# A change to a kernel

A Trainium2 kernel in raw Bass. Each change is traced through the code before it is run; then its result is given, and at the end why.

## The inputs

From the reference program:

~~~python
kernel_name = 'mk_conv_attn_hybrid_d2_conv_nchw128_a9adb0'
~~~

The reference program's inputs, by name, type and shape:

~~~text
x: float32 [2, 128, 48, 48]
L0_conv_Wx: float32 [128, 128]
L0_conv_bx: float32 [128]
L0_conv_Wp: float32 [128, 128]
L0_conv_bp: float32 [128]
L0_conv_f_conv_w: float32 [64, 4]
L0_conv_f_conv_b: float32 [64]
L0_conv_f_Wd: float32 [64, 64]
L0_conv_f_bd: float32 [64]
L0_conv_f_WB: float32 [64, 64]
L0_conv_f_WC: float32 [64, 64]
L0_conv_f_Alog: float32 [64, 64]
L0_conv_f_D: float32 [64]
L0_conv_r_conv_w: float32 [64, 4]
L0_conv_r_conv_b: float32 [64]
L0_conv_r_Wd: float32 [64, 64]
L0_conv_r_bd: float32 [64]
L0_conv_r_WB: float32 [64, 64]
L0_conv_r_WC: float32 [64, 64]
L0_conv_r_Alog: float32 [64, 64]
L0_conv_r_D: float32 [64]
L1_attn_w_qkv: float32 [128, 3072]
L1_attn_w_out: float32 [1024, 128]
L1_attn_b_out: float32 [128]
L1_ffn_router_w: float32 [128, 8]
L1_ffn_router_b: float32 [8]
L1_ffn_expert_w: float32 [8, 128, 128]
L1_ffn_expert_b: float32 [8, 128]
~~~

## The kernel

This version passes the check below. Parts that the changes do not touch are left out, as marked.

~~~python
from contextlib import ExitStack
import concourse.bass as bass
from concourse import mybir
ALU = mybir.AluOpType
ACT = mybir.ActivationFunctionType
AX = mybir.AxisListType
F32 = mybir.dt.float32
F16 = mybir.dt.float16
BF16 = mybir.dt.bfloat16
ds = bass.ds
P = 128
NB = 2
L = 48 * 48
NT = L // P
TT = NB * NT
W = 384
NC = L // W
D2 = P // 2
NS = 64
TAPS = 4
NG = 4
GS = NS // NG
NPAIR = NS // 2
H = 8
E = 8
SCALE = float(P) ** -0.5
BANK = 512
class Mem:
    def __init__(self, nc, ctx):
        self.nc, self.ctx = nc, ctx
    def sb(self, name, shape, dt=F32):
        return self.ctx.enter_context(self.nc.sbuf_tensor(name, shape, dt))
    def ps(self, name, shape, dt=F32):
        return self.ctx.enter_context(self.nc.psum_tensor(name, shape, dt))
    def sem(self, name):
        return self.ctx.enter_context(self.nc.semaphore(name))
def load_phase(nc, m, dram, sbuf):
    loaded = m.sem("loaded")
    n = len(sbuf)
    with nc.Block() as block:
        @block.sync
        def _(sp):
            for name in sbuf:
                sp.dma_start(sbuf[name][:], dram[name]).then_inc(loaded, 16)
            sp.wait_ge(loaded, 16 * n)
def stem_phase(nc, m, s):
    xin, u, xt, delta, dx = s["xin"], s["u"], s["xt"], s["delta"], s["dx"]
    par, ident = s["par"], s["ident"]
    bx, cb, bd, dd = (par[:, k:k + 1] for k in (0, 1, 2, 3))
    taps = [par[:, 4 + k:5 + k] for k in range(TAPS)]
    xg = delta
    stats = m.sb("gn_stats", [P, NB, NC, 6])
# ... lines 53 to 57 left out
    eps = m.sb("gn_eps", [P, 1])
    gps = m.ps("gn_ps", [P, BANK])
    proj = m.ps("proj_ps", [P, 4, BANK])
    dve = m.sem("stem_dve")
    stats_in = m.sem("moments_ready")
    group_ps = m.sem("group_ready")
    var_in = m.sem("gvar_ready")
    std_in = m.sem("gstd_ready")
    xg_in = m.sem("xg_ready")
    u_ps = m.sem("u_ps_ready")
    u_in = m.sem("u_ready")
    v_in = m.sem("conv_ready")
    e_in = m.sem("silu_exp_ready")
    xt_in = m.sem("xt_ready")
    z_ps = m.sem("z_ps_ready")
    z_abs = m.sem("z_abs_ready")
    z_used = m.sem("z_ps_used")
    z_exp = m.sem("z_exp_ready")
    u1_in = m.sem("one_plus_exp_ready")
    ln_in = m.sem("ln_ready")
    const_in = m.sem("stem_const")
    with nc.Block() as block:
        @block.vector
        def _(v):
            count = 0
            def link(ins):
                nonlocal count
                count += 1
                ins.then_inc(dve, 1)
                v.wait_ge(dve, count)
            nc.vector.memset(eps[:], 1e-5).then_inc(const_in, 1)
            nc.vector.memset(u[:, :, 0:TAPS - 1], 0.0)
            nc.vector.memset(s["state"][:], 0.0)
            for b in range(NB):
                for c in range(NC):
                    last = nc.vector.bn_stats(stats[:, b, c, :], xin[:, b, c * W:(c + 1) * W])
            link(last)
            for b in range(NB):
                last = nc.vector.bn_aggr(mv[:, b, :], stats[:, b, :, :])
            link(last)
            nc.vector.tensor_copy(moments[:, :, 0], mv[:, :, 0])
            link(nc.vector.tensor_tensor(moments[:, :, 1], mv[:, :, 0], mv[:, :, 0], ALU.mult))
            nc.vector.tensor_tensor(moments[:, :, 1], moments[:, :, 1], mv[:, :, 1],
                                    ALU.add).then_inc(stats_in, 1)
            v.wait_ge(group_ps, 1)
            link(nc.vector.tensor_copy(group[:], gps[:, 0:2 * NB].rearrange("p (b k) -> p b k", b=NB)))
            link(nc.vector.tensor_tensor(gvar[:], group[:, :, 0], group[:, :, 0], ALU.mult))
            nc.vector.tensor_tensor(gvar[:], group[:, :, 1], gvar[:], ALU.subtract).then_inc(var_in, 1)
            v.wait_ge(std_in, 1)
            link(nc.vector.reciprocal(rstd[:], gvar[:]))
            for b in range(NB):
                nc.vector.tensor_scalar(xg[:, b, :], xin[:, b, :], group[:, b, 0:1], rstd[:, b:b + 1],
                                        ALU.subtract, ALU.mult).then_inc(xg_in, 1)
            for b in range(NB):
                v.wait_ge(u_in, 2 * NC * (b + 1))
                link(nc.vector.tensor_scalar(xt[:, b, :], u[:, b, 0:L], taps[0], cb, ALU.mult, ALU.add))
                for k in range(1, TAPS):
                    ins = nc.vector.scalar_tensor_tensor(out=xt[:, b, :], in0=u[:, b, k:k + L], scalar=taps[k],
                                                         in1=xt[:, b, :], op0=ALU.mult, op1=ALU.add)
                    if k < TAPS - 1:
                        link(ins)
                ins.then_inc(v_in, 1)
            for b in range(NB):
                v.wait_ge(e_in, b + 1)
                link(nc.vector.tensor_scalar(dx[:, b, :], dx[:, b, :], 1.0, None, ALU.add))
                link(nc.vector.reciprocal(dx[:, b, :], dx[:, b, :]))
                nc.vector.tensor_tensor(xt[:, b, :], xt[:, b, :], dx[:, b, :], ALU.mult).then_inc(xt_in, 1)
            for b in range(NB):
                v.wait_ge(z_exp, b + 1)
                scr = s["scratch"][:, b, :]
                link(nc.vector.tensor_scalar(scr, dx[:, b, :], 1.0, None, ALU.add))
                nc.vector.scalar_tensor_tensor(out=dx[:, b, :], in0=scr, scalar=1.0, in1=dx[:, b, :],
                                               op0=ALU.subtract, op1=ALU.subtract).then_inc(u1_in, 1)
                v.wait_ge(u1_in, b + 1)
                link(nc.vector.tensor_tensor(delta[:, b, :], delta[:, b, :], dx[:, b, :], ALU.subtract))
                v.wait_ge(ln_in, b + 1)
                link(nc.vector.tensor_tensor(delta[:, b, :], delta[:, b, :], scr, ALU.add))
                link(nc.vector.tensor_tensor(dx[:, b, :], delta[:, b, :], xt[:, b, :], ALU.mult))
        @block.tensor
        def _(pe):
            pe.wait_ge(stats_in, 1)
            nc.tensor.matmul(gps[:, 0:2 * NB], s["gavg"][:], moments[:].rearrange("p b k -> p (b k)"),
                             start=True, stop=True).then_inc(group_ps, 1)
            for b in range(NB):
                pe.wait_ge(xg_in, b + 1)
                for c in range(NC):
                    k = b * NC + c
                    if k >= 4:
                        pe.wait_ge(u_in, 2 * (k - 3))
                    nc.tensor.matmul(proj[:, k % 4, 0:W], s["wxT"][:], xg[:, b, c * W:(c + 1) * W],
                                     start=True, stop=True).then_inc(u_ps, 1)
            for b in range(NB):
                pe.wait_ge(xt_in, b + 1)
                for c in range(NC):
                    k = b * NC + c
                    if k < 4:
                        pe.wait_ge(u_in, 2 * NB * NC)
                    else:
                        pe.wait_ge(z_used, k - 3)
                    nc.tensor.matmul(proj[:, k % 4, 0:W], s["wd"][:], xt[:, b, c * W:(c + 1) * W],
                                     start=True, stop=True).then_inc(z_ps, 1)
        @block.scalar
        def _(act):
            act.wait_ge(const_in, 1)
            act.wait_ge(var_in, 1)
            nc.scalar.activation(gvar[:], gvar[:], ACT.Sqrt, bias=eps[:]).then_inc(std_in, 1)
            for b in range(NB):
                for c in range(NC):
                    k = b * NC + c
                    act.wait_ge(u_ps, k + 1)
                    lo = TAPS - 1 + c * W
                    nc.scalar.activation(u[0:D2, b, lo:lo + W], proj[0:D2, k % 4, 0:W], ACT.Identity,
                                         bias=bx[0:D2]).then_inc(u_in, 1)
                    hi = TAPS - 1 + L - 1 - c * W
                    nc.scalar.activation(u[D2:P, b, hi - W + 1:hi + 1][:, ::-1], proj[D2:P, k % 4, 0:W],
                                         ACT.Identity, bias=bx[D2:P]).then_inc(u_in, 1)
            for b in range(NB):
                act.wait_ge(v_in, b + 1)
                nc.scalar.activation(dx[:, b, :], xt[:, b, :], ACT.Exp, scale=-1.0).then_inc(e_in, 1)
            for b in range(NB):
                act.wait_ge(xt_in, b + 1)
                for c in range(NC):
                    k = b * NC + c
                    act.wait_ge(z_ps, k + 1)
                    cols = slice(c * W, (c + 1) * W)
                    nc.scalar.activation(dx[:, b, cols], proj[:, k % 4, 0:W], ACT.Abs,
                                         bias=bd).then_inc(z_abs, 1)
                    nc.scalar.activation(delta[:, b, cols], proj[:, k % 4, 0:W], ACT.Relu,
                                         bias=bd).then_inc(z_used, 1)
                act.wait_ge(z_abs, NC * (b + 1))
                nc.scalar.activation(dx[:, b, :], dx[:, b, :], ACT.Exp, scale=-1.0).then_inc(z_exp, 1)
            for b in range(NB):
                act.wait_ge(u1_in, b + 1)
                nc.scalar.activation(s["scratch"][:, b, :], s["scratch"][:, b, :], ACT.Ln).then_inc(ln_in, 1)
            nc.scalar.activation(s["alog"][:], s["alog"][:], ACT.Exp).then_inc(const_in, 1)
            act.wait_ge(const_in, 2)
            nc.scalar.mul(s["aneg"][:], s["alog"][:], -1.0)
        @block.gpsimd
        def _(pool):
            nc.gpsimd.tensor_scalar(s["dd"][:], ident[:], dd, None, ALU.mult)
            nc.gpsimd.tensor_copy(s["sel"][:], s["sel32"][:])
def split_phase(nc, m, s, b):
    xt, parts = s["xt"], s["parts"]
    ps = m.ps(f"bc_ps{b}", [P, 4, 2, BANK])
    rest = m.sb(f"bc_rest{b}", [P, 4, 2, W])
    ps_ready = m.sem(f"bc_ps_ready{b}")
# ... lines 204 to 206 left out
    third = m.sem(f"third_part{b}")
    jobs = [(g, c) for g in range(2 * NG) for c in range(0, NC, 2)]
    def out(g, c, rows):
        return parts[rows, g, c * W:(c + 2) * W].rearrange("p (j w) -> p j w", j=2)
    with nc.Block() as block:
        @block.tensor
        def _(pe):
            for k, (g, c) in enumerate(jobs):
                if k >= 4:
                    pe.wait_ge(rest_in, k - 3)
                for j in range(2):
                    mm = nc.tensor.matmul(ps[:, k % 4, j, 0:W], s["bcw"][:, g, :],
                                          xt[:, b, (c + j) * W:(c + j + 1) * W], start=True, stop=True)
                mm.then_inc(ps_ready, 1)
        @block.scalar
        def _(act):
            for k, (g, c) in enumerate(jobs):
                act.wait_ge(ps_ready, k + 1)
                nc.scalar.copy(out(g, c, slice(0, P)), ps[:, k % 4, :, 0:W]).then_inc(first, 1)
                if k >= 1:
                    g1, c1 = jobs[k - 1]
                    act.wait_ge(rest_in, k)
                    nc.scalar.copy(out(g1, c1, slice(D2, P)), rest[D2:P, (k - 1) % 4]).then_inc(second, 1)
            act.wait_ge(rest_in, len(jobs))
            nc.scalar.copy(out(*jobs[-1], slice(D2, P)), rest[D2:P, (len(jobs) - 1) % 4]).then_inc(second, 1)
        @block.vector
        def _(v):
            for k, (g, c) in enumerate(jobs):
                v.wait_ge(first, k + 1)
                if k >= 4:
                    v.wait_ge(third, k - 3)
                nc.vector.tensor_tensor(rest[D2:P, k % 4], ps[D2:P, k % 4, :, 0:W], out(g, c, slice(D2, P)),
                                        ALU.subtract).then_inc(rest_in, 1)
        @block.gpsimd
        def _(pool):
            rows = slice(96, P)
            for k, (g, c) in enumerate(jobs):
                pool.wait_ge(second, k + 1)
                nc.gpsimd.tensor_tensor(out(g, c, rows), rest[rows, k % 4], out(g, c, rows),
                                        ALU.subtract).then_inc(third, 1)
def scan_phase(nc, m, s, b):
    xt, delta, dx, u = s["xt"], s["delta"], s["dx"], s["u"]
    parts, sel, aneg, state = s["parts"], s["sel"], s["aneg"], s["state"]
    bps = m.ps(f"b_ps{b}", [P, 2, BANK])
    cps = m.ps(f"c_ps{b}", [P, 2, BANK])
    da = m.ps(f"da_ps{b}", [P, 2, BANK])
    yps = m.ps(f"y_ps{b}", [P, BANK])
    dbx = m.sb(f"dbx{b}", [P, 2, 2, W])
    hh = m.sb(f"h{b}", [P, 2, 2, W])
    csb = m.sb(f"c_sb{b}", [P, 2, 2, W])
    prod = m.sb(f"ch{b}", [P, 2, 2, W])
    names = ("b_ready", "c_ready", "c_copied", "da_ready", "dbx_ready", "scanned", "prod_ready",
             "state_saved", "summed", "y_taken")
    (b_ready, c_ready, c_copied, da_ready, dbx_ready, scanned, prod_ready,
     state_saved, summed, y_taken) = (m.sem(f"{n}{b}") for n in names)
    last_pair = NC * NPAIR - 1
    def pairs(engine, step):
        for c in range(NC):
            head = 1 if c else 3
            for q in range(head):
                step(c, q, q % 2, c * NPAIR + q)
            with engine.Fori(head // 2, NPAIR // 2 - 1) as k:
                q = 2 * k + 1
                step(c, q, 1, c * NPAIR + q)
                step(c, q + 1, 0, c * NPAIR + q + 1)
            step(c, NPAIR - 1, 1, c * NPAIR + NPAIR - 1)
    with nc.Block() as block:
        @block.tensor
        def _(pe):
            def broadcast(c, q, n):
                for base, ps, used, ready in ((0, bps, dbx_ready, b_ready), (NG, cps, c_copied, c_ready)):
                    if isinstance(n, int):
                        if n >= 1:
                            pe.wait_ge(used, n)
                        g, i = q // (GS // 2), q % (GS // 2)
                        rhs = parts[:, base + g, c * W:(c + 1) * W]
                        lhs = [sel[:, (2 * i + j) * P:(2 * i + j + 1) * P] for j in range(2)]
                    else:
                        pe.wait_ge(used, n)
                        g, i = q // (GS // 2), q % (GS // 2)
                        flat = parts[:].rearrange("p g l -> p (g l)")
                        rhs = flat[:, ds(g * L + (base * L + c * W), W)]
                        lhs = [sel[:, ds(i * (2 * P) + j * P, P)] for j in range(2)]
                    for j in range(2):
                        mm = nc.tensor.matmul(ps[:, j, 0:W], lhs[j], rhs, start=True, stop=True)
                    mm.then_inc(ready, 1)
            def add(par, n, closes=False):
                pe.wait_ge(prod_ready, n + 1)
                for j in range(2):
                    mm = nc.tensor.matmul(yps[:, 0:W], s["ident"][:], prod[:, par, j, :],
                                          start=False, stop=closes and j == 1)
                mm.then_inc(summed, 1)
            def step(c, q, par, n):
                first = isinstance(q, int) and q == 0
                last = isinstance(q, int) and q == NPAIR - 1
                if not last:
                    broadcast(c, q + 1, n + 1)
                elif n < last_pair:
                    broadcast(c + 1, 0, n + 1)
                if first:
                    if c >= 1:
                        add(1 - par, n - 1, closes=True)
                        pe.wait_ge(y_taken, 2 * c)
                    nc.tensor.matmul(yps[:, 0:W], s["dd"][:], xt[:, b, c * W:(c + 1) * W],
                                     start=True, stop=False)
                else:
                    add(1 - par, n - 1)
            broadcast(0, 0, 0)
            pairs(pe, step)
            add(1, last_pair, closes=True)
        @block.scalar
        def _(act):
            def take_y(c):
                act.wait_ge(summed, (c + 1) * NPAIR)
                lo, hi = TAPS - 1 + c * W, TAPS - 1 + L - 1 - c * W
                nc.scalar.copy(u[0:D2, b, lo:lo + W], yps[0:D2, 0:W]).then_inc(y_taken, 1)
                nc.scalar.copy(u[D2:P, b, hi - W + 1:hi + 1][:, ::-1], yps[D2:P, 0:W]).then_inc(y_taken, 1)
            def step(c, q, par, n):
                early = isinstance(n, int) and n < 1
                for j in range(2):
                    if not early:
                        act.wait_ge(scanned, 2 * n - 1 + j)
                    nc.scalar.activation(da[:, j, 0:W], delta[:, b, c * W:(c + 1) * W], ACT.Exp,
                                         scale=aneg[:, 2 * q + j:2 * q + j + 1] if isinstance(q, int)
                                         else aneg[:, ds(2 * q + j, 1)]).then_inc(da_ready, 1)
                act.wait_ge(c_ready, n + 1)
                if not (isinstance(n, int) and n < 2):
                    act.wait_ge(prod_ready, n - 1)
                nc.scalar.copy(csb[:, par], cps[:, :, 0:W]).then_inc(c_copied, 1)
                if c >= 1 and isinstance(q, int) and q == 0:
                    take_y(c - 1)
            pairs(act, step)
            take_y(NC - 1)
        @block.vector
        def _(v):
            def step(c, q, par, n):
                v.wait_ge(b_ready, n + 1)
                dxc = dx[:, b, c * W:(c + 1) * W].rearrange("p (o w) -> p o w", o=1).broadcast_to([P, 2, W])
                nc.vector.tensor_tensor(dbx[:, par], bps[:, :, 0:W], dxc, ALU.mult).then_inc(dbx_ready, 1)
                if not (isinstance(n, int) and n < 2):
                    v.wait_ge(state_saved, n - 1)
                v.wait_ge(dbx_ready, n + 1)
                for j in range(2):
                    v.wait_ge(da_ready, 2 * n + 1 + j)
                    initial = state[:, 2 * q + j:2 * q + j + 1] if isinstance(q, int) else \
                        state[:, ds(2 * q + j, 1)]
                    nc.vector.tensor_tensor_scan(hh[:, par, j, :], da[:, j, 0:W], dbx[:, par, j, :],
                                                 initial if c else 0.0, ALU.mult,
                                                 ALU.add).then_inc(scanned, 1)
            pairs(v, step)
        @block.gpsimd
        def _(pool):
            def step(c, q, par, n):
                pool.wait_ge(scanned, 2 * n + 2)
                pool.wait_ge(c_copied, n + 1)
                if not (isinstance(n, int) and n < 2):
                    pool.wait_ge(summed, n - 1)
                nc.gpsimd.tensor_tensor(prod[:, par], hh[:, par], csb[:, par], ALU.mult).then_inc(prod_ready, 1)
                keep = state[:, 2 * q:2 * q + 2] if isinstance(q, int) else state[:, ds(2 * q, 2)]
                nc.gpsimd.tensor_copy(keep, hh[:, par, :, W - 1]).then_inc(state_saved, 1)
            pairs(pool, step)
def token_phase(nc, m, s):
    t, u, xin, ident = s["t"], s["u"], s["xin"], s["ident"]
    tok_hi, tok_lo, xT_hi, xT_lo = s["tok_hi"], s["tok_lo"], s["xT_hi"], s["xT_lo"]
    tps = m.ps("t_ps", [P, 2, 4, P])
    xps = m.ps("xh_ps", [P, 2, 4, P])
    stats = m.sb("ln1_stats", [P, TT, 6])
    mv = m.sb("ln1_mv", [P, TT, 2])
# ... lines 375 to 390 left out
    NQ = TT // 4
    with nc.Block() as block:
        @block.tensor
        def _(pe):
            for k in range(NQ):
                if k >= 2:
                    pe.wait_ge(t_in, k - 1)
                for r in range(4):
                    b, i = divmod(4 * k + r, NT)
                    lo = TAPS - 1 + i * P
                    nc.tensor.matmul(tps[:, k % 2, r, :], u[:, b, lo:lo + P], s["wpT"][:],
                                     start=True, stop=False)
                    mm = nc.tensor.matmul(tps[:, k % 2, r, :], xin[:, b, i * P:(i + 1) * P], ident[:],
                                          start=False, stop=True)
                mm.then_inc(t_ps, 1)
            pe.wait_ge(ones_in, 1)
            for k in range(NQ):
                if k >= 2:
                    pe.wait_ge(xlo, k - 1)
                for r in range(4):
                    mm = nc.tensor.transpose(xps[:, k % 2, r, :], xh[:, 4 * k + r, :], ident[:])
                mm.then_inc(x_ps, 1)
        @block.vector
        def _(v):
            nc.vector.memset(eps[:], 1e-5)
            for k in range(NQ):
                v.wait_ge(t_ps, k + 1)
                bp = s["rows"][:, 0:P].rearrange("p (o c) -> p o c", o=1).broadcast_to([P, 4, P])
                nc.vector.tensor_tensor(t[:, 4 * k:4 * k + 4, :], tps[:, k % 2], bp, ALU.add).then_inc(t_in, 1)
            v.wait_ge(t_in, NQ)
            for k in range(TT):
                last = nc.vector.bn_stats(stats[:, k, :], t[:, k, :])
            last.then_inc(st, 1)
            v.wait_ge(st, 1)
            for k in range(TT):
                last = nc.vector.bn_aggr(mv[:, k, :], stats[:, k, :])
            last.then_inc(mv_in, 1)
            v.wait_ge(std_in, 1)
            nc.vector.reciprocal(rstd[:], std[:]).then_inc(rstd_in, 1)
            v.wait_ge(rstd_in, 1)
            for k in range(TT):
                last = nc.vector.tensor_scalar(xh[:, k, :], t[:, k, :], mv[:, k, 0:1], rstd[:, k:k + 1],
                                               ALU.subtract, ALU.mult)
            last.then_inc(xh_in, 1)
            v.wait_ge(xh_in, 1)
            nc.vector.memset(xh[:, :, 0], 1.0).then_inc(ones_in, 1)
            bo = s["rows"][:, P:2 * P].rearrange("p (o c) -> p o c", o=1).broadcast_to([P, TT, P])
            nc.vector.tensor_tensor(t[:], t[:], bo, ALU.add)
            for k in range(NQ):
                v.wait_ge(xhi, k + 1)
                cols = slice(4 * k * P, (4 * k + 4) * P)
                nc.vector.tensor_tensor(xT_lo[:, cols], xps[:, k % 2].rearrange("p r t -> p (r t)"),
                                        xT_hi[:, cols], ALU.subtract).then_inc(xlo, 1)
        @block.scalar
        def _(act):
            act.wait_ge(mv_in, 1)
            nc.scalar.activation(std[:], mv[:, :, 1], ACT.Sqrt, bias=eps[:]).then_inc(std_in, 1)
            for k in range(NQ):
                act.wait_ge(x_ps, k + 1)
                nc.scalar.copy(xT_hi[:, 4 * k * P:(4 * k + 4) * P],
                               xps[:, k % 2].rearrange("p r t -> p (r t)")).then_inc(xhi, 1)
        @block.gpsimd
        def _(pool):
            pool.wait_ge(ones_in, 1)
            nc.gpsimd.tensor_copy(tok_hi[:], xh[:]).then_inc(hi_in, 1)
            pool.wait_ge(hi_in, 1)
            nc.gpsimd.tensor_tensor(tok_lo[:], xh[:], tok_hi[:], ALU.subtract)
def weight_phase(nc, m, s):
# ... lines 459 to 472 left out
    with nc.Block() as block:
        @block.vector
        def _(v):
            count = 0
            def link(ins):
                nonlocal count
                count += 1
                ins.then_inc(step_in, 1)
                v.wait_ge(step_in, count)
            for k in range(3):
                for h in range(H):
                    last = nc.vector.tensor_scalar(dT[:, k, h, :], wqkvT[:, k, h, :], wqkvT[:, k, h, 0:1],
                                                   None, ALU.subtract)
            last.then_inc(d_in, 1)
            nc.vector.memset(vo[:], 0.0)
            v.wait_ge(w_ps, 1)
            qk = wps[:, 0:2].rearrange("p a r e -> p (a r) e")
            nc.vector.tensor_reduce(ext[:, 0, :], qk, AX.X, ALU.max)
            link(nc.vector.tensor_reduce(ext[:, 1, :], qk, AX.X, ALU.min))
            nc.vector.scalar_tensor_tensor(out=big[:], in0=ext[:, 1, :], scalar=-1.0, in1=ext[:, 0, :],
                                           op0=ALU.mult, op1=ALU.max).then_inc(big_in, 1)
            v.wait_ge(all_in, 1)
            link(nc.vector.tensor_scalar(allbig[:], allbig[:], 1e-30, None, ALU.max))
            link(nc.vector.reciprocal(inv[:], allbig[:]))
            nc.vector.tensor_scalar(escale[:], allbig[:], SCALE, None, ALU.mult)
            for h in range(H):
                last = nc.vector.tensor_scalar(mn[:, h, :], wps[:, h // 4, h % 4, :], inv[:, h:h + 1], None,
                                               ALU.mult)
            link(last)
            link(nc.vector.tensor_copy(m_hi[:], mn[:].rearrange("p h e -> p (h e)")))
            nc.vector.tensor_tensor(m_lo[:], mn[:].rearrange("p h e -> p (h e)"), m_hi[:], ALU.subtract)
            v.wait_ge(w_ps, 2)
            nc.vector.tensor_copy(vo[:, :, 0:P], wps[:, 2:4].rearrange("p a r e -> p (a r) e"))
            nc.vector.memset(vo[0:1, :, P:P + 1], 1.0)
            nc.vector.tensor_copy(s["ident16"][:], s["ident"][:])
        @block.tensor
        def _(pe):
            pe.wait_ge(d_in, 1)
            for h in range(H):
                mm = nc.tensor.matmul(wps[:, h // 4, h % 4, :], dT[:, 0, h, :], dT[:, 1, h, :],
                                      start=True, stop=True)
            mm.then_inc(w_ps, 1)
            for h in range(H):
                mm = nc.tensor.matmul(wps[:, 2 + h // 4, h % 4, :], dT[:, 2, h, :], wo[:, h, :],
                                      start=True, stop=True)
            mm.then_inc(w_ps, 1)
        @block.gpsimd
        def _(pool):
            pool.wait_ge(big_in, 1)
            nc.gpsimd.partition_all_reduce(allbig[:], big[:], P, bass.bass_isa.ReduceOp.max).then_inc(all_in, 1)
def attention_phase(nc, m, s):
    t, xT_hi, xT_lo, tok_hi, tok_lo = s["t"], s["xT_hi"], s["xT_lo"], s["tok_hi"], s["tok_lo"]
    m_hi, m_lo, vo, escale, ident16 = s["m_hi"], s["m_lo"], s["vo"], s["escale"], s["ident16"]
    NF = NB * H * NC
    KP = NT // 2
    RING = 3 * NC
    TC = W // P
# ... lines 530 to 539 left out
    scale = m.sb("head_scale", [P, 2])
# ... lines 541 to 544 left out
    OW = P + 1
# ... lines 546 to 568 left out
    def image(F):
        return F // (H * NC)
    def at(F):
        return (F % RING) * W
    def tile(F):
        return image(F) * NT + (F % NC) * TC
    def head(F):
        return (F // NC) % H
    LEAD = 2 * NC
    MLEAD = NC
    def schedule(engine, body):
        def turn(G, half, proj=True, mx=True, row=True, main=True, prev=True):
            body(G, half, proj, mx, row, main, prev)
        for G in range(2):
            turn(G, G, mx=False, row=False, main=False, prev=False)
        with engine.Fori(1, MLEAD // 2) as k:
            G = 2 * k
# ... lines 586 to 589 left out
        with engine.Fori((MLEAD + 2) // 2, LEAD // 2) as k:
            G = 2 * k
# ... lines 592 to 595 left out
        with engine.Fori((LEAD + 2) // 2, NF // 2) as k:
            G = 2 * k
            turn(G, 0)
            turn(G + 1, 1)
        with engine.Fori(NF // 2, (NF + MLEAD) // 2) as k:
            G = 2 * k
# ... lines 602 to 605 left out
        with engine.Fori((NF + MLEAD + 2) // 2, (NF + LEAD) // 2) as k:
            G = 2 * k
            turn(G, 0, proj=False, mx=False, row=False)
            turn(G + 1, 1, proj=False, mx=False, row=False)
    def wait(engine, sem, value):
        if not isinstance(value, int) or value > 0:
            engine.wait_ge(sem, value)
    with nc.Block() as block:
        @block.tensor
        def _(pe):
# ... lines 616 to 631 left out
            def project(G):
                cols = ds(image(G) * L + (G % NC) * W, W)
                w = ds(head(G) * P, P)
                nc.tensor.matmul(misc[:, 0:W], m_hi[:, w], xT_hi[:, cols], start=True, stop=False)
                nc.tensor.matmul(misc[:, 0:W], m_hi[:, w], xT_lo[:, cols], start=False, stop=False)
                nc.tensor.matmul(misc[:, 0:W], m_lo[:, w], xT_hi[:, cols], start=False,
                                 stop=True).then_inc(q_ps, 1)
            def weighted_sum(kp, F, n):
                if kp == 0:
# ... lines 641 to 650 left out
                mm.then_inc(pv_done, 1)
            def output(F, par):
                pe.wait_ge(z_in, F + 1)
                w = ds(head(F) * OW, OW)
                for i in range(TC):
                    mm = nc.tensor.matmul(out_ps[:, i, :], z[:, par, i * P:(i + 1) * P], vo_flat[:, w],
                                          start=True, stop=True)
                mm.then_inc(o_ps, 1)
            def body(G, half, proj, mx, row, main, prev):
                F, M, R = G - LEAD, G - MLEAD, G - MLEAD - 1
# ... lines 661 to 709 left out
        def _(act):
            def take_z(F, par):
                act.wait_ge(pv_done, (F + 1) * KP)
                wait(act, o_ps, F)
                nc.scalar.copy(z[:, par, :], pvps[:, 0:W]).then_inc(z_in, 1)
            def body(G, half, proj, mx, row, main, prev):
                F, R = G - LEAD, G - MLEAD - 1
                if main:
                    nc.scalar.copy(scale[:, half:half + 1], escale[:, ds(head(F), 1)]).then_inc(scale_in, 1)
                    act.wait_ge(scale_in, F + 1)
                for kp in range(KP):
                    if kp == 0 and proj:
                        act.wait_ge(q_ps, G + 1)
                        nc.scalar.copy(q_hi[:, ds(at(G), W)], misc[:, 0:W]).then_inc(qh_in, 1)
                    if kp == 2 and prev:
                        take_z(F - 1, 1 - half)
                    if kp == 3 and row:
                        act.wait_ge(row_ps, R + 1)
                        nc.scalar.copy(q_hi[0:1, ds(at(R), W)], misc[0:1, 0:W]).then_inc(row_in, 1)
                    if main:
                        n = F * KP + kp
                        src = sps[:, (half + kp) % 2, :, 0:W]
                        sc = scale[:, half:half + 1]
                        act.wait_ge(s_ready, n + 1)
                        wait(act, pv_done, n - 2)
                        nc.scalar.activation(p_hi[:, kp % 3], src, ACT.Exp, scale=sc).then_inc(exp_hi, 1)
                        wait(act, lo_in, n - 2)
                        nc.scalar.activation(p32[:, kp % 3], src, ACT.Exp, scale=sc).then_inc(exp_in, 1)
            schedule(act, body)
            take_z(NF - 1, 1)
        @block.vector
        def _(v):
            def add_output(F, par):
                v.wait_ge(o_ps, F + 1)
                nc.vector.reciprocal(rl[:, par, :], out_ps[:, :, P]).then_inc(rl_in, 1)
                v.wait_ge(rl_in, F + 1)
                for i in range(TC):
                    tok = t_flat[:, ds((tile(F) + i) * P, P)]
                    ins = nc.vector.scalar_tensor_tensor(out=tok, in0=out_ps[:, i, 0:P],
                                                         scalar=rl[:, par, i:i + 1], in1=tok,
                                                         op0=ALU.mult, op1=ALU.add)
                ins.then_inc(o_in, 1)
            def body(G, half, proj, mx, row, main, prev):
                F, M, R = G - LEAD, G - MLEAD, G - MLEAD - 1
                if row:
                    v.wait_ge(mx_part, (R + 1) * KP)
                    nc.vector.tensor_reduce(mx_sb[:, 1 - half, :], mxp[:, 1 - half], AX.X,
                                            ALU.max).then_inc(mx_in, 1)
                    v.wait_ge(mx_in, R + 1)
                    nc.vector.tensor_scalar(mneg[:, 1 - half, :], mx_sb[:, 1 - half, :], -1.0, None,
                                            ALU.mult).then_inc(mneg_in, 1)
                for kp in range(KP):
                    n, nm = F * KP + kp, M * KP + kp
                    if mx:
                        v.wait_ge(mx_ps, nm + 1)
                        nc.vector.tensor_reduce(mxp[:, half, kp // 3, kp % 3:kp % 3 + 1], mps[:, :, 0:W],
                                                AX.XY, ALU.max).then_inc(mx_part, 1)
                    if kp == 0 and proj:
                        v.wait_ge(qh_in, G + 1)
                        cols = ds(at(G), W)
                        nc.vector.tensor_tensor(q_lo[:, cols], misc[:, 0:W], q_hi[:, cols],
                                                ALU.subtract).then_inc(ql_in, 1)
                    if kp == 5 and prev:
                        add_output(F - 1, 1 - half)
                    if main:
                        v.wait_ge(exp_in, n + 1)
                        wait(v, pv_done, n - 2)
                        nc.vector.tensor_tensor(p_lo[:, kp % 3], p32[:, kp % 3], p_hi[:, kp % 3],
                                                ALU.subtract).then_inc(lo_in, 1)
            schedule(v, body)
            add_output(NF - 1, 1)
def expert_phase(nc, m, s, out):
# ... lines 782 to 788 left out
    x2T = m.sb("x2T", [P, TT, P])
    lg = m.sb("logits", [P, TT, E])
    before = m.sb("before", [P, E, E])
# ... lines 792 to 802 left out
    eps_ps = m.ps("expert_ps", [P, 2, 2, BANK])
# ... lines 804 to 812 left out
    w_in = m.sem("weight_ready")
    e_ps = m.sem("expert_ps_ready")
    e_used = m.sem("expert_added")
    stored = [m.sem(f"stored{j}") for j in range(2)]
    NQ = TT // 4
    with nc.Block() as block:
        @block.vector
        def _(v):
            count = 0
            def link(ins):
                nonlocal count
                count += 1
                ins.then_inc(dve, 1)
                v.wait_ge(dve, count)
            nc.vector.memset(eps[:], 1e-5)
            link(nc.vector.memset(before[:], 0.0))
            for e in range(1, E):
                nc.vector.memset(before[:, e, 0:e], 1.0)
            for k in range(TT):
                last = nc.vector.bn_stats(stats[:, k, :], t[:, k, :])
            link(last)
            for k in range(TT):
                last = nc.vector.bn_aggr(mv[:, k, :], stats[:, k, :])
            last.then_inc(mv_in, 1)
            v.wait_ge(std_in, 1)
            link(nc.vector.reciprocal(rstd[:], std[:]))
            for k in range(TT):
                ins = nc.vector.tensor_scalar(x2[:, k, :], t[:, k, :], mv[:, k, 0:1], rstd[:, k:k + 1],
                                              ALU.subtract, ALU.mult)
                if k % 4 == 3:
                    ins.then_inc(x2_in, 1)
            v.wait_ge(r_ps, 1)
            rb = s["rows"][:, 2 * P:2 * P + E].rearrange("p (o c) -> p o c", o=1).broadcast_to([P, TT, E])
            link(nc.vector.tensor_tensor(lg[:], rps[:, 0:TT * E].rearrange("p (t e) -> p t e", t=TT), rb,
                                         ALU.add))
            link(nc.vector.tensor_reduce(top[:], lg[:], AX.X, ALU.max))
            full = [P, TT, E, E]
            topb = top[:].rearrange("p (t o) -> p t o", o=1).broadcast_to([P, TT, E])
            nc.vector.tensor_tensor(ex[:], lg[:], topb, ALU.subtract).then_inc(sub_in, 1)
            mine = lg[:].rearrange("p t (e o) -> p t e o", o=1).broadcast_to(full)
            other = lg[:].rearrange("p t (o j) -> p t o j", o=1).broadcast_to(full)
            pre = before[:].rearrange("p (o e) j -> p o e j", o=1).broadcast_to(full)
            nc.vector.tensor_tensor(gt[:], other, mine, ALU.is_gt)
            link(nc.vector.tensor_tensor(eq[:], other, mine, ALU.is_equal))
            link(nc.vector.tensor_tensor(eq[:], eq[:], pre, ALU.mult))
            link(nc.vector.tensor_tensor(gt[:], gt[:], eq[:], ALU.add))
            link(nc.vector.tensor_reduce(rank[:], gt[:], AX.X, ALU.add))
            v.wait_ge(ex_in, 1)
            link(nc.vector.scalar_tensor_tensor(out=ex[:], in0=rank[:], scalar=2.0, in1=ex[:],
                                                op0=ALU.is_lt, op1=ALU.mult))
            link(nc.vector.tensor_reduce(den[:], ex[:], AX.X, ALU.add))
            link(nc.vector.reciprocal(den[:], den[:]))
            denb = den[:].rearrange("p (t o) -> p t o", o=1).broadcast_to([P, TT, E])
            nc.vector.tensor_tensor(wgt[:], ex[:], denb, ALU.mult).then_inc(w_in, 1)
            v.wait_ge(w_in, 1)
            for k in range(0, TT, 2):
                v.wait_ge(e_ps, k + 2)
                for e in range(E):
                    for r in range(2):
                        if e:
                            v.wait_ge(e_used, k * E + 2 * e + r - 1)
                        nc.vector.scalar_tensor_tensor(
                            out=t[:, k + r, :], in0=eps_ps[:, r, e // 4, (e % 4) * P:(e % 4 + 1) * P],
                            scalar=wgt[:, k + r, e:e + 1], in1=t[:, k + r, :], op0=ALU.mult,
                            op1=ALU.add).then_inc(e_used, 1)
        @block.tensor
        def _(pe):
            for k in range(NQ):
                pe.wait_ge(x2_in, k + 1)
                if k >= 2:
                    pe.wait_ge(a_used, k - 1)
                for r in range(4):
                    mm = nc.tensor.transpose(aps[:, k % 2, r * P:(r + 1) * P], x2[:, 4 * k + r, :], ident[:])
                mm.then_inc(a_ps, 1)
            pe.wait_ge(a_used, NQ)
            for k in range(TT):
                mm = nc.tensor.matmul(rps[:, k * E:(k + 1) * E], x2T[:, k, :], s["rw"][:], start=True,
                                      stop=True)
            mm.then_inc(r_ps, 1)
            def experts(k):
                if k >= 2:
                    pe.wait_ge(e_used, (k // 2) * 2 * E)
                for j in range(2):
                    mm = nc.tensor.matmul(eps_ps[:, k % 2, j, :], x2T[:, k, :],
                                          s["ew"][:, 4 * j:4 * j + 4, :].rearrange("p e c -> p (e c)"),
                                          start=True, stop=True)
                mm.then_inc(e_ps, 1)
            def result(k):
                pe.wait_ge(a_used, NQ + NQ + k - 1 if k >= 1 else 2 * NQ)
                pe.wait_ge(e_used, (4 * k + 4) * E)
                for r in range(4):
                    i = 4 * k + r
                    o = aps[:, k % 2, r * P:(r + 1) * P]
                    nc.tensor.matmul(o, t[:, i, :], ident[:], start=True, stop=False)
                    mm = nc.tensor.matmul(o, s["eb"][:], wT[:, i * P:(i + 1) * P], start=False, stop=True)
                mm.then_inc(a_ps, 1)
            experts(0)
            experts(1)
            pe.wait_ge(w_in, 1)
            for k in range(NQ):
                pe.wait_ge(a_used, NQ + k - 1)
                for r in range(4):
                    mm = nc.tensor.transpose(aps[0:E, k % 2, r * P:(r + 1) * P], wgt[:, 4 * k + r, :],
                                             ident[:])
                mm.then_inc(a_ps, 1)
            for k in range(2, TT):
                experts(k)
                if k % 4 == 1:
                    result((k - 5) // 4)
            result(NQ - 1)
        @block.scalar
        def _(act):
            act.wait_ge(mv_in, 1)
            nc.scalar.activation(std[:], mv[:, :, 1], ACT.Sqrt, bias=eps[:]).then_inc(std_in, 1)
            for k in range(NQ):
                act.wait_ge(a_ps, k + 1)
                nc.scalar.copy(x2T[:, 4 * k:4 * k + 4, :].rearrange("p r t -> p (r t)"),
                               aps[:, k % 2, :]).then_inc(a_used, 1)
            act.wait_ge(sub_in, 1)
            nc.scalar.activation(ex[:], ex[:], ACT.Exp).then_inc(ex_in, 1)
            for k in range(NQ):
                act.wait_ge(a_ps, NQ + k + 1)
                nc.scalar.copy(wT[:, 4 * k * P:(4 * k + 4) * P], aps[0:E, k % 2, :]).then_inc(a_used, 1)
            for k in range(NQ):
                act.wait_ge(a_ps, 2 * NQ + k + 1)
                if k >= 2:
                    act.wait_ge(stored[k % 2], 16 * SPL[k - 2])
                nc.scalar.copy(ob[:, k % 2, :], aps[:, k % 2, :]).then_inc(a_used, 1)
        @block.sync
        def _(sp):
            for k in range(NQ):
                sp.wait_ge(a_used, 2 * NQ + k + 1)
                for b, lo, hi in SPANS[k]:
                    off = lo - 4 * k * P
                    sp.dma_start(out[b, :, lo - b * L:hi - b * L],
                                 ob[:, k % 2, off:off + hi - lo]).then_inc(stored[k % 2], 16)
            for k in (NQ - 2, NQ - 1):
                sp.wait_ge(stored[k % 2], 16 * SPL[k])
def spans(k):
    lo, hi = 4 * k * P, (4 * k + 4) * P
    return [(b, max(lo, b * L), min(hi, (b + 1) * L)) for b in range(NB)
            if max(lo, b * L) < min(hi, (b + 1) * L)]
SPANS = [spans(k) for k in range(TT // 4)]
SPL = [sum(len(x) for x in SPANS[k % 2:k + 1:2]) for k in range(TT // 4)]
def hybrid_kernel(nc, dram, out):
    with ExitStack() as ctx:
        m = Mem(nc, ctx)
        s = {"ident": m.sb("ident", [P, P]), "t": None}
        s["rows"] = m.sb("rows", [P, 2 * P + E])
        s["rw"] = m.sb("rw", [P, E])
        s["ew"] = m.sb("ew", [P, E, P])
        s["eb"] = m.sb("eb", [E, P])
        s["wpT"] = m.sb("wpT", [P, P])
        with ExitStack() as outer:
            mo = Mem(nc, outer)
            s["xin"] = mo.sb("xin", [P, NB, L])
            s["u"] = mo.sb("u", [P, NB, L + TAPS - 1])
            with ExitStack() as inner:
                mi = Mem(nc, inner)
                for name, shape in (("par", [P, 8]), ("alog", [P, NS]), ("aneg", [P, NS]), ("wxT", [P, P]),
                                    ("wd", [P, P]), ("dd", [P, P]), ("gavg", [P, P]),
                                    ("state", [P, NS]), ("bcw", [P, 2 * NG, P])):
                    s[name] = mi.sb(name, shape)
                s["sel"] = mi.sb("sel", [P, GS * P], BF16)
                for name in ("xt", "delta", "dx"):
                    s[name] = mi.sb(name, [P, NB, L])
# ... lines 979 to 987 left out
                    s["parts"] = Mem(nc, part).sb("parts", [P, 2 * NG, L], BF16)
# ... lines 989 to 1025 left out
    par = np.zeros((P, 8), f32)
# ... lines 1027 to 1034 left out
    for which, name in enumerate(("WB", "WC")):
# ... lines 1036 to 1040 left out
    sel = np.zeros((P, GS, P), f32)
# ... lines 1042 to 1058 left out
def kernel(**inputs):
    import numpy as np
    from concourse import bacc
    from concourse.bass_utils import run_bass_kernel_spmd
    nc = bacc.Bacc("TRN2", target_bir_lowering=False, num_devices=1)
    arrays = {f"in_{k}": np.ascontiguousarray(v) for k, v in _layout(inputs).items()}
    dram = {k[3:]: nc.dram_tensor(k, a.shape, mybir.dt.from_np(a.dtype), kind="ExternalInput").ap()
            for k, a in arrays.items()}
    out = nc.dram_tensor("out", (NB, P, L), F32, kind="ExternalOutput").ap()
    hybrid_kernel(nc, dram, out)
    r = run_bass_kernel_spmd(nc, [arrays], core_ids=[0])
    return r.results[0]["out"].reshape(NB, P, 48, 48)
~~~

## The check

Each version is built for the chip and then run in the instruction-level simulator with its race detector on. The run must end, and the outputs must be finite and agree with the reference within bounds. A version can fail by a data race, a semaphore race, a deadlock, NaN or inf, wrong values, a read of memory that it has not written, or a refusal by the build. The simulator fills memory that was never written with NaN and refuses most reads of bytes that still belong to an earlier tile. The race detector takes semaphore waits and drains, with what follows from them, as order. Queue order serves between TensorE's matmuls and transposes, except in the row-tile case below; on another engine it does not order a compute instruction's write after an earlier compute instruction's read, whatever the distance. It also counts as data races, when nothing orders them, two engines on one PSUM bank and 32-partition quadrant, reads included; two matmuls from different row tiles of one tiling mode into one bank and quadrant; and two Pool instructions in which different Q7 cores both read or both write the same 16 partitions, the cores being counted from each operand's start partition. A wait on an engine's compute instruction covers its earlier compute instructions. Most reads of SBUF or PSUM bytes last written under another tensor's name are refused, padding included.

## Change 1, to the kernel above

~~~diff
--- before.py
+++ after.py
@@ -67,7 +67,6 @@
     u_ps = m.sem("u_ps_ready")
     u_in = m.sem("u_ready")
     v_in = m.sem("conv_ready")
-    e_in = m.sem("silu_exp_ready")
     xt_in = m.sem("xt_ready")
     z_ps = m.sem("z_ps_ready")
     z_abs = m.sem("z_abs_ready")
@@ -117,11 +116,6 @@
                     if k < TAPS - 1:
                         link(ins)
                 ins.then_inc(v_in, 1)
-            for b in range(NB):
-                v.wait_ge(e_in, b + 1)
-                link(nc.vector.tensor_scalar(dx[:, b, :], dx[:, b, :], 1.0, None, ALU.add))
-                link(nc.vector.reciprocal(dx[:, b, :], dx[:, b, :]))
-                nc.vector.tensor_tensor(xt[:, b, :], xt[:, b, :], dx[:, b, :], ALU.mult).then_inc(xt_in, 1)
             for b in range(NB):
                 v.wait_ge(z_exp, b + 1)
                 scr = s["scratch"][:, b, :]
@@ -173,7 +167,7 @@
                                          ACT.Identity, bias=bx[D2:P]).then_inc(u_in, 1)
             for b in range(NB):
                 act.wait_ge(v_in, b + 1)
-                nc.scalar.activation(dx[:, b, :], xt[:, b, :], ACT.Exp, scale=-1.0).then_inc(e_in, 1)
+                nc.scalar.activation(xt[:, b, :], xt[:, b, :], ACT.Silu).then_inc(xt_in, 1)
             for b in range(NB):
                 act.wait_ge(xt_in, b + 1)
                 for c in range(NC):
@@ -265,31 +259,37 @@
             head = 1 if c else 3
             for q in range(head):
                 step(c, q, q % 2, c * NPAIR + q)
-            with engine.Fori(head // 2, NPAIR // 2 - 1) as k:
+            with engine.Fori(head // 2, NPAIR // 2 - 2) as k:
                 q = 2 * k + 1
                 step(c, q, 1, c * NPAIR + q)
                 step(c, q + 1, 0, c * NPAIR + q + 1)
-            step(c, NPAIR - 1, 1, c * NPAIR + NPAIR - 1)
+            for q in range(NPAIR - 3, NPAIR):
+                step(c, q, q % 2, c * NPAIR + q)
     with nc.Block() as block:
         @block.tensor
         def _(pe):
-            def broadcast(c, q, n):
-                for base, ps, used, ready in ((0, bps, dbx_ready, b_ready), (NG, cps, c_copied, c_ready)):
-                    if isinstance(n, int):
-                        if n >= 1:
-                            pe.wait_ge(used, n)
-                        g, i = q // (GS // 2), q % (GS // 2)
-                        rhs = parts[:, base + g, c * W:(c + 1) * W]
-                        lhs = [sel[:, (2 * i + j) * P:(2 * i + j + 1) * P] for j in range(2)]
-                    else:
-                        pe.wait_ge(used, n)
-                        g, i = q // (GS // 2), q % (GS // 2)
-                        flat = parts[:].rearrange("p g l -> p (g l)")
-                        rhs = flat[:, ds(g * L + (base * L + c * W), W)]
-                        lhs = [sel[:, ds(i * (2 * P) + j * P, P)] for j in range(2)]
-                    for j in range(2):
-                        mm = nc.tensor.matmul(ps[:, j, 0:W], lhs[j], rhs, start=True, stop=True)
-                    mm.then_inc(ready, 1)
+            def broadcast(c, q, n, base, ps, used, ready):
+                if not (isinstance(n, int) and n < 1):
+                    pe.wait_ge(used, n)
+                if isinstance(q, int):
+                    c, q = (c + 1, q - NPAIR) if q >= NPAIR else (c, q)
+                    g, i = q // (GS // 2), q % (GS // 2)
+                    rhs = parts[:, base + g, c * W:(c + 1) * W]
+                    lhs = [sel[:, (2 * i + j) * P:(2 * i + j + 1) * P] for j in range(2)]
+                else:
+                    g, i = q // (GS // 2), q % (GS // 2)
+                    flat = parts[:].rearrange("p g l -> p (g l)")
+                    rhs = flat[:, ds(g * L + (base * L + c * W), W)]
+                    lhs = [sel[:, ds(i * (2 * P) + j * P, P)] for j in range(2)]
+                for j in range(2):
+                    mm = nc.tensor.matmul(ps[:, j, 0:W], lhs[j], rhs, start=True, stop=True)
+                mm.then_inc(ready, 1)
+            def broadcast_b(c, q, n):
+                if not (isinstance(n, int) and n > last_pair):
+                    broadcast(c, q, n, 0, bps, dbx_ready, b_ready)
+            def broadcast_c(c, q, n):
+                if not (isinstance(n, int) and n > last_pair):
+                    broadcast(c, q, n, NG, cps, c_copied, c_ready)
             def add(par, n, closes=False):
                 pe.wait_ge(prod_ready, n + 1)
                 for j in range(2):
@@ -298,11 +298,8 @@
                 mm.then_inc(summed, 1)
             def step(c, q, par, n):
                 first = isinstance(q, int) and q == 0
-                last = isinstance(q, int) and q == NPAIR - 1
-                if not last:
-                    broadcast(c, q + 1, n + 1)
-                elif n < last_pair:
-                    broadcast(c + 1, 0, n + 1)
+                broadcast_c(c, q + 1, n + 1)
+                broadcast_b(c, q + 2, n + 2)
                 if first:
                     if c >= 1:
                         add(1 - par, n - 1, closes=True)
@@ -311,7 +308,9 @@
                                      start=True, stop=False)
                 else:
                     add(1 - par, n - 1)
-            broadcast(0, 0, 0)
+            broadcast_b(0, 0, 0)
+            broadcast_c(0, 0, 0)
+            broadcast_b(0, 1, 1)
             pairs(pe, step)
             add(1, last_pair, closes=True)
         @block.scalar
@@ -339,10 +338,11 @@
             take_y(NC - 1)
         @block.vector
         def _(v):
-            def step(c, q, par, n):
+            def times_b(c, par, n):
                 v.wait_ge(b_ready, n + 1)
                 dxc = dx[:, b, c * W:(c + 1) * W].rearrange("p (o w) -> p o w", o=1).broadcast_to([P, 2, W])
                 nc.vector.tensor_tensor(dbx[:, par], bps[:, :, 0:W], dxc, ALU.mult).then_inc(dbx_ready, 1)
+            def step(c, q, par, n):
                 if not (isinstance(n, int) and n < 2):
                     v.wait_ge(state_saved, n - 1)
                 v.wait_ge(dbx_ready, n + 1)
@@ -353,6 +353,11 @@
                     nc.vector.tensor_tensor_scan(hh[:, par, j, :], da[:, j, 0:W], dbx[:, par, j, :],
                                                  initial if c else 0.0, ALU.mult,
                                                  ALU.add).then_inc(scanned, 1)
+                    if j == 0 and not (isinstance(n, int) and n == last_pair):
+                        if not (isinstance(n, int) and n < 1):
+                            v.wait_ge(scanned, 2 * n)
+                        times_b(c + (isinstance(q, int) and q == NPAIR - 1), 1 - par, n + 1)
+            times_b(0, 0, 0)
             pairs(v, step)
         @block.gpsimd
         def _(pool):
@@ -866,8 +871,9 @@
             nc.vector.tensor_tensor(wgt[:], ex[:], denb, ALU.mult).then_inc(w_in, 1)
             v.wait_ge(w_in, 1)
             for k in range(0, TT, 2):
-                v.wait_ge(e_ps, k + 2)
                 for e in range(E):
+                    if e % 4 == 0:
+                        v.wait_ge(e_ps, k + 1 + e // 4)
                     for r in range(2):
                         if e:
                             v.wait_ge(e_used, k * E + 2 * e + r - 1)
@@ -890,13 +896,14 @@
                                       stop=True)
             mm.then_inc(r_ps, 1)
             def experts(k):
-                if k >= 2:
-                    pe.wait_ge(e_used, (k // 2) * 2 * E)
                 for j in range(2):
-                    mm = nc.tensor.matmul(eps_ps[:, k % 2, j, :], x2T[:, k, :],
-                                          s["ew"][:, 4 * j:4 * j + 4, :].rearrange("p e c -> p (e c)"),
-                                          start=True, stop=True)
-                mm.then_inc(e_ps, 1)
+                    if k >= 2:
+                        pe.wait_ge(e_used, (k - 2) * E + (j + 1) * E)
+                    for r in range(2):
+                        mm = nc.tensor.matmul(eps_ps[:, r, j, :], x2T[:, k + r, :],
+                                              s["ew"][:, 4 * j:4 * j + 4, :].rearrange("p e c -> p (e c)"),
+                                              start=True, stop=True)
+                    mm.then_inc(e_ps, 1)
             def result(k):
                 pe.wait_ge(a_used, NQ + NQ + k - 1 if k >= 1 else 2 * NQ)
                 pe.wait_ge(e_used, (4 * k + 4) * E)
@@ -907,7 +914,6 @@
                     mm = nc.tensor.matmul(o, s["eb"][:], wT[:, i * P:(i + 1) * P], start=False, stop=True)
                 mm.then_inc(a_ps, 1)
             experts(0)
-            experts(1)
             pe.wait_ge(w_in, 1)
             for k in range(NQ):
                 pe.wait_ge(a_used, NQ + k - 1)
@@ -915,10 +921,10 @@
                     mm = nc.tensor.transpose(aps[0:E, k % 2, r * P:(r + 1) * P], wgt[:, 4 * k + r, :],
                                              ident[:])
                 mm.then_inc(a_ps, 1)
-            for k in range(2, TT):
+            for k in range(2, TT, 2):
                 experts(k)
-                if k % 4 == 1:
-                    result((k - 5) // 4)
+                if k % 4 == 0:
+                    result(k // 4 - 1)
             result(NQ - 1)
         @block.scalar
         def _(act):
~~~

### Trace

1. Hunks in diff order.
 - Stem: semaphore `e_in` is dropped. The DVE loop (`+1`, reciprocal, multiply) goes, with its `e_in` wait and `xt_in` increment. ACT now writes `xt` in place with `ACT.Silu` and increments `xt_in`.
 - `pairs`: the loop ends one trip earlier, and three static steps follow.
 - PE scan: `broadcast` is split into B and C parts. B runs two pairs ahead, C one.
 - DVE scan: `times_b` moves between the two scans of the previous pair (`dbx`, `bps`, `scanned`, `dbx_ready`).
 - Experts: `eps_ps` is filled two tokens at a time, half by half, with new `e_ps`/`e_used` counts and a new loop step.

2. Stem: are all waits of the removed block replaced? The block waited on `e_in`, whose producer read `xt` after `act.wait_ge(v_in, b + 1)`. That wait remains before Silu, and `v_in` sits on the last tap, which follows linked taps. `xt` is thus finished by DVE before ACT rewrites it elementwise at the same addresses. PE reads `xt` after `xt_in >= b+1`, now an ACT count. DVE's late read of `xt` follows `z_exp`, an ACT instruction after both Silus, so a wait on it covers them.

3. Does `dx` still have a writer before its first read? `ACT.Abs` writes it for all six column blocks, `z_abs >= 6(b+1)` precedes the Exp, and DVE follows `z_exp`. The removed `dx` values fed only the removed code. No `e_in` use remains in the printed code. `xt_in` reaches 2 from ACT alone, and ACT waits on values that it has already issued, so nothing blocks. Mathematically, v/(1+exp(-v)) is Silu; the Trainium skill, ScalarE: Activation LUTs, lists `Silu` among the functions. The skill does not say how the simulator models it, which is a remaining uncertainty rather than a fault.

4. `pairs` coverage. For c=0, head is 3: q=0,1,2; k=1..13 gives q=3..28; then 29,30,31. For c>=1: q=0; k=0..13 gives 1..28; then 29,30,31. Every pair occurs once and parities alternate. The largest symbolic B index is 28+2=30, so no symbolic q crosses a chunk. Static q=30 gives B index 32, and q=31 gives C index 32 and B index 33; `(c + 1, q - NPAIR)` maps these to 0, 0 and 1. For the final chunk n exceeds `last_pair`=191 and the helpers skip: C at n=192, B at 192 and 193. The symbolic g is at most 30//8=3 and i at most 7, so the last `sel` column is 7*256+128+128=2048, the allocated width.

5. Is `bps` safe with B two ahead in a single buffer? B(n) waits `dbx_ready >= n`, meaning the product of pair n-1 has read both banks. B(0) has no predecessor; B(1) waits for 1; B(2), in PE step 0, waits for 2. DVE's `times_b` for n waits `b_ready >= n+1`. PE and DVE therefore alternate on those two banks. `cps` keeps `c_copied >= n` and `c_ready >= n+1`.

6. Is `dbx[:, 1 - par]` overwritten while still read? In step n the write for pair n+1 reuses the slot of pair n-1, read by scans numbered 2n-1 and 2n. `v.wait_ge(scanned, 2 * n)` covers both. At n=0 the slot is fresh. At n=100 the wait is for 200, exactly the end of pair 99. The j=1 scan then reads `dbx[:, par]`, the other slot. Step n+1 waits `dbx_ready >= n+2`, which counts this product.

7. Chunk index: static q=31 passes c+1 with pair (c+1, 0), and symbolic q adds `False`, hence c. At n=191 the product is skipped, so `dbx_ready` ends at 192 and no seventh chunk is touched.

8. Deadlock, first trips: PE issues B0 and C0, then waits `dbx_ready` 1 for B1. DVE opens with `times_b(0,0,0)`, needing only B0. PE step 0 wants `c_copied` 1, which ACT gives after `da` and C0; then B2 wants `dbx_ready` 2, given after the first scan of pair 0 with B1 present. PE next seeds `yps`.

9. A middle step n: C(n+1) wants ACT's copy n. ACT needs `scanned` 2n-1 and 2n, `c_ready` n+1 from PE step n-1, and `prod_ready` n-1. B(n+2) wants DVE's product n+1 in step n, which needs B(n+1) from PE step n-1, `da_ready` 2n+1, and `state_saved` n-1 from pool step n-2. That pool step wants `summed` n-3; PE has already added pairs through n-2. Every dependency points to an earlier step or an earlier instruction in this one. At a chunk start, ACT's copy n and both `da` writes precede `take_y`, so PE passes its broadcasts and performs the closing add before waiting `y_taken` 2c. No cycle appears.

10. Other scan hazards: `da` bank j is rewritten after `scanned` 2n-1+j, precisely scan j of pair n-1, and the two j use different banks. `hh[par]` is rewritten after `state_saved` n-1, covering pool's reads of pair n-2. `prod` is rewritten after `summed` n-1.

11. Expert counts: `experts(k)` increments `e_ps` to k+1 after half 0 of both tokens and to k+2 after half 1. DVE waits k+1 at e=0 and k+2 at e=4: values 1,2 for k=0, and 35,36 for k=34. DVE goes e-major, two increments per e. Half 0 of pair k-2 ends at (k-2)*8+8 and half 1 at k*8, matching `(k - 2) * E + (j + 1) * E`. For k=2 these are 8 and 16.

12. Does PE ever write a bank DVE is reading? While half 1 of the old pair is read, PE refills half 0: banks `[r,0]` against `[r,1]`, each 512 fp32 and thus separate banks, a distinction that the Trainium skill, PSUM, draws. Token index k+r ends at 35, within TT=36.

13. Results: k=4,8,...,32 issue results 0..7, and the tail issues 8. `result(0)` after `experts(4)` wants `e_used` 32, already demanded by that call's j=1. `result(7)` wants 256, reached by pair 30. The last wants 288 after pair 34. The `aps` order and `a_used` waits keep their sequence, so the new loop parity closes here.

14. Weighing: no race, cycle or wrong index was found. The riskiest new access is the early `dbx[:, 1 - par]` write, closed by `v.wait_ge(scanned, 2 * n)`. The residual doubt is Silu's modelling and the symbolic index expressions in the builder. The forecast is a pass.

Verdict before the run: it passes the check (chance of passing: 82 in 100).

### Result

The version passed the check.

## Why change 1 passed

A near version failed with a data race:

~~~text
RaceCondition: Single-core race (core 0)
WRITE(dbx0) without proper synchronization with prior op READ(dbx0) which is DVE instruction #71, but this WRITE is only synchronized with DVE instructions through #70.
Prior Instruction I-2173 : DVE TensorScalarPtr wait:S[da_ready0]>=1 out=[dt.float32@h0_set:[[1536, 128], [1, 384]]] in=[dt.float32@da_ps0_set:[[1024, 128], [1, 384]], 0, dt.float32@dbx0_set:[[1536, 128], [1, 384]]] op0=AluOpType.mult reverse0=False op1=AluOpType.add reverse1=False apply_transpose=False is_tensor_scalar_addr=False is_scalar_tensor_tensor=True is_tensor_tensor_scan=True negate_second_output=False  update:S[scanned0]++1
[cut]
~~~

From that version to this one (the hunks that bear on the fault; 3 others are left out):

~~~diff
--- before.py
+++ after.py
@@ -344,6 +344,4 @@
                 nc.vector.tensor_tensor(dbx[:, par], bps[:, :, 0:W], dxc, ALU.mult).then_inc(dbx_ready, 1)
             def step(c, q, par, n):
-                if not (isinstance(n, int) and n == last_pair):
-                    times_b(c + (isinstance(q, int) and q == NPAIR - 1), 1 - par, n + 1)
                 if not (isinstance(n, int) and n < 2):
                     v.wait_ge(state_saved, n - 1)
@@ -356,4 +354,8 @@
                                                  initial if c else 0.0, ALU.mult,
                                                  ALU.add).then_inc(scanned, 1)
+                    if j == 0 and not (isinstance(n, int) and n == last_pair):
+                        if not (isinstance(n, int) and n < 1):
+                            v.wait_ge(scanned, 2 * n)
+                        times_b(c + (isinstance(q, int) and q == NPAIR - 1), 1 - par, n + 1)
             times_b(0, 0, 0)
             pairs(v, step)
~~~

The most fragile access is the early product `nc.vector.tensor_tensor(dbx[:, par], ...)` in `times_b`: in step n it overwrites slot `1 - par`, which the scans of pair n-1 have just read. The line that keeps it right is `v.wait_ge(scanned, 2 * n)`, since pair n-1 ends with `scanned` counts 2n-1 and 2n.

The near version called `times_b` at the top of `step`, without that wait. Its message names DVE instruction #71, a scan of `dbx0` waiting `da_ready0` at 1, which is the j=0 scan of pair 0. The racing write itself is cut off. It is likely the product for pair 2 in step 1. That write waits only `b_ready` 3, and PE reached it after `dbx_ready` 2, the product of pair 1. That product is likely #70, issued just before the scans, which would explain "only synchronized with DVE instructions through #70".

In the passing version step 1 waits `scanned` 2 first, covering both scans of pair 0. The j=0 placement alone would not suffice: `da_ready` 3 implies only `scanned` 1, leaving the j=1 scan open (not run).

The deciding rule is from the check: queue order on a non-TensorE engine does not order a compute instruction's write after an earlier compute instruction's read.

On a chip. No chip run of this version is shown, and a pass in the simulator leaves that open.

The trace in hindsight. The forecast was right. Step 6 decided it: it asked whether `dbx[:, 1 - par]` is overwritten while still read and closed that with `v.wait_ge(scanned, 2 * n)`, the line the near version lacks. Recounted: pair n-1 yields `scanned` 2n-1 and 2n; at n=100 the wait of 200 is the end of pair 99. Steps 4, 9, 11 and 13 also recount correctly: q 3..28 and 1..28, `sel` end 2048, `e_used` 8 and 16, 32, 256 and 288. The result settles, for this check, the doubts of step 14 on Silu's modelling and on the symbolic indices. No step rested on left-out lines.

To carry over. When a producer is moved ahead of its consumers in a double-buffered loop on one non-TensorE engine, check that a completion wait counts every earlier read of the slot it overwrites; waits on its input alone may reach only the earlier producer.
